# A change to a kernel

A Trainium2 kernel in raw Bass. Each change is traced through the code before it is run; then its result is given, and at the end why.

## The inputs

From the reference program:

~~~python
kernel_name = 'mk_xattn_ffn_d4_seqx_r8_f832e8'
~~~

The reference program's inputs, by name, type and shape:

~~~text
x: float32 [8, 256, 128]
ctx_768: float32 [8, 512, 96]
L0_xattn_Wq: float32 [128, 128]
L0_xattn_bq: float32 [128]
L0_xattn_Wk: float32 [96, 128]
L0_xattn_bk: float32 [128]
L0_xattn_Wv: float32 [96, 128]
L0_xattn_bv: float32 [128]
L0_xattn_Wo: float32 [128, 128]
L0_xattn_bo: float32 [128]
L0_xattn_ln_gamma: float32 [128]
L0_xattn_ln_beta: float32 [128]
L0_ffn_ln_g: float32 [128]
L0_ffn_ln_b: float32 [128]
L0_ffn_rW: float32 [128, 8]
L0_ffn_rb: float32 [8]
L0_ffn_W1: float32 [8, 128, 256]
L0_ffn_b1: float32 [8, 256]
L0_ffn_W2: float32 [8, 256, 128]
L0_ffn_b2: float32 [8, 128]
L1_xattn_W_d2v: float32 [128, 96]
L1_xattn_b_d2v: float32 [128]
L1_xattn_W_img: float32 [128, 128]
L1_xattn_b_img: float32 [128]
L1_xattn_W_txt: float32 [128, 128]
L1_xattn_b_txt: float32 [128]
L1_xattn_W_att0: float32 [64, 128]
L1_xattn_b_att0: float32 [64]
L1_xattn_W_att1: float32 [64, 128]
L1_xattn_b_att1: float32 [64]
L1_xattn_W_f1: float32 [512, 256]
L1_xattn_b_f1: float32 [512]
L1_xattn_W_f2: float32 [128, 512]
L1_xattn_b_f2: float32 [128]
L1_ffn_ln_g: float32 [128]
L1_ffn_ln_b: float32 [128]
L1_ffn_attn_w: float32 [128, 128]
L1_ffn_attn_b: float32 [128]
L1_ffn_gate_w: float32 [128, 8]
L1_ffn_w1: float32 [8, 128, 512]
L1_ffn_b1: float32 [8, 512]
L1_ffn_w2: float32 [8, 512, 128]
L1_ffn_b2: float32 [8, 128]
L1_ffn_next_w: float32 [128, 128]
L1_ffn_next_b: float32 [128]
L2_xattn_Wq: float32 [128, 512]
L2_xattn_Wk: float32 [96, 512]
L2_xattn_Wv: float32 [96, 512]
L2_xattn_Wo: float32 [512, 128]
L2_xattn_bo: float32 [128]
L2_ffn_W_Q: float32 [128, 128]
L2_ffn_W_K: float32 [128, 128]
L2_ffn_W_O: float32 [128, 128]
L2_ffn_W_inv: float32 [128, 128]
L2_ffn_V_fwd: float32 [8, 128, 64]
L2_ffn_W_fwd: float32 [8, 128, 64]
L2_ffn_U_fwd: float32 [8, 128, 64]
L2_ffn_b_fwd: float32 [8, 128]
L2_ffn_V_inv: float32 [8, 128, 64]
L2_ffn_W_inv_exp: float32 [8, 128, 64]
L2_ffn_U_inv: float32 [8, 128, 64]
L2_ffn_b_inv: float32 [8, 128]
L2_ffn_router_w1: float32 [128, 128]
L2_ffn_router_b1: float32 [128]
L2_ffn_router_w2: float32 [8, 128]
L2_ffn_router_b2: float32 [8]
L2_ffn_alpha_bi: float32 []
L2_ffn_expert_bias: float32 [8]
L3_xattn_Wq: float32 [128, 1024]
L3_xattn_Wk: float32 [96, 1024]
L3_xattn_Wv: float32 [96, 1024]
L3_xattn_Wo: float32 [1024, 128]
L3_xattn_bo: float32 [128]
L3_ffn_Wr: float32 [128, 8]
L3_ffn_br: float32 [8]
L3_ffn_W1: float32 [8, 128, 128]
L3_ffn_b1: float32 [8, 128]
L3_ffn_W2: float32 [8, 128, 128]
L3_ffn_b2: float32 [8, 128]
~~~

## The kernel

This version passes the check below. Parts that the changes do not touch are left out, as marked.

~~~python
from collections import namedtuple
from contextlib import ExitStack
import concourse.bass as bass
import numpy as np
from concourse import mybir
F32 = mybir.dt.float32
F32R = mybir.dt.float32r
BF16 = mybir.dt.bfloat16
I32 = mybir.dt.int32
ALU = mybir.AluOpType
ACT = mybir.ActivationFunctionType
AX = mybir.AxisListType
P = 128
B, T, D = 8, 256, 128
S, DC = 512, 96
N = B * T
TILES = N // P
TPB = T // P
KT = S // P
# ... lines 20 to 41 left out
    def __init__(self, engine, sem, per_turn=0):
        self.engine, self.sem, self.per_turn = engine, sem, per_turn
# ... lines 44 to 53 left out
class Scope:
# ... lines 55 to 57 left out
    def sb(self, name, shape, dtype=F32):
        return self.ctx.enter_context(self.nc.sbuf_tensor(f"{self.name}_{name}", shape, dtype))
    def ps(self, name, shape=(P, 512), dtype=F32):
        return self.ctx.enter_context(self.nc.psum_tensor(f"{self.name}_{name}_ps", list(shape), dtype))
    def sem(self, name):
        sem = self.ctx.enter_context(self.nc.semaphore(f"{self.name}_{name}"))
# ... lines 64 to 83 left out
def wait(e, sem, count):
    if not isinstance(count, int) or count > 0:
        e.wait_ge(sem, count)
# ... lines 87 to 92 left out
def bcast(ap, shape):
    return ap.to_broadcast(shape)
# ... lines 95 to 133 left out
    def gpsimd(self, e, b):
        for n in range(self.norms):
            e.wait_ge(self.var_ready, self.norms * b + n + 1)
            e.tensor_tensor(self.rstd[:, :], self.var[:, :], self.g.neg_half[:, 0:self.tiles],
                            ALU.pow).then_inc(self.rstd_ready, 1)
# ... lines 139 to 143 left out
class AllTiles:
# ... lines 145 to 162 left out
    def vector(self, e):
# ... lines 164 to 168 left out
        def statistics(norm, half):
            nonlocal done
            first = done
            for i in half_of(half):
                if norm:
                    e.wait_ge(self.outer_ready, i + 1)
                e.bn_stats(self.stats[:, i, :], source(norm, i)).then_inc(self.stats_ready, 1)
# ... lines 176 to 185 left out
        def apply(norm, half):
            out, ready = (self.outer, self.outer_ready) if norm + 1 < self.norms else (self.z, self.z_ready)
            e.wait_ge(self.rstd_ready, self.HALVES * norm + half + 1)
# ... lines 189 to 202 left out
    def gpsimd(self, e):
        for n in range(self.HALVES * self.norms):
            tiles = slice(n % self.HALVES * self.HT, (n % self.HALVES + 1) * self.HT)
            if n >= self.HALVES:
                e.wait_ge(self.outer_ready, TILES)
            e.wait_ge(self.var_ready, n + 1)
            e.tensor_tensor(self.rstd[:, tiles], self.var[:, tiles], self.g.neg_half[:, tiles],
                            ALU.pow).then_inc(self.rstd_ready, 1)
# ... lines 211 to 215 left out
def load_stage(nc, g, a):
    with ExitStack() as ctx:
        s = Scope(nc, ctx, "load")
        rows = g.ctx_rows
        turned = [s.ps(f"turned{i}") for i in range(2)]
# ... lines 221 to 224 left out
        filled = s.sem("filled")
        block = s.block()
        @block.sync
        def _(sp):
            sp.dma_start(g.const[:, :], a["constants"]).then_inc(const_loaded, 16)
            sp.dma_start(rows[:, :, :].rearrange("p (b t) d -> p b (t d)", t=KT),
                         a["ctx_768"].rearrange("b (p t) d -> p b (t d)", t=KT)).then_inc(ctx_loaded, 16)
# ... lines 232 to 236 left out
        def _(e):
            e.memset(g.neg_half[:, :], -0.5).then_inc(filled, 1)
            e.memset(g.ones[:, :], 1.0).then_inc(filled, 1)
            e.memset(g.magic[:, :], MAGIC).then_inc(filled, 1)
            e.wait_ge(filled, 3)
            e.memset(g.ctxT[DC:DC + 1, :], 1.0).then_inc(filled, 1)
            e.wait_ge(filled, 4)
        @block.tensor
        def _(e):
            e.wait_ge(const_loaded, 16 * (2 + len(g.loads_first)))
            e.wait_ge(ctx_loaded, 16)
            for b in range(B):
                if b >= 2:
                    e.wait_ge(ctx_kept, b - 1)
                for t in range(KT):
                    last = e.transpose(turned[b % 2][0:DC, t * P:(t + 1) * P], rows[:, KT * b + t, :], g.ident)
                last.then_inc(ctx_turned, 1)
            e.wait_ge(ctx_kept, B - 1)
            e.transpose(turned[0][:, 0:g.vectors_used], g.vector_rows[0:g.vectors_used, :],
                        g.ident[0:g.vectors_used, 0:g.vectors_used]).then_inc(ctx_turned, 1)
        @block.scalar
        def _(e):
            for b in range(B):
                e.wait_ge(ctx_turned, b + 1)
                e.activation(g.ctxT[0:DC, b * S:(b + 1) * S], turned[b % 2][0:DC, :], ACT.Copy).then_inc(ctx_kept, 1)
            e.wait_ge(ctx_turned, B + 1)
            e.activation(g.vectors[:, 0:g.vectors_used], turned[0][:, 0:g.vectors_used], ACT.Copy).then_inc(ctx_kept, 1)
            e.wait_ge(ctx_kept, B + 1)
def l0_attention(nc, g, a):
    HEADS, HD = 16, 8
    GROUPS, GH = 4, 4
    STEPS = GROUPS * KT
    STACK = 4 * D
    with ExitStack() as ctx:
# ... lines 271 to 280 stand in the diff
        qclamped = s.sb("q_clamped", [P, TPB])
        kscale_next = s.sb("k_scale_next", [P, KT])
        kscale = s.sb("k_scale", [P, KT])
# ... lines 284 to 297 stand in the diff
        oT = s.sb("oT", [P, T])
        y = s.sb("y", [P, TPB, D])
        stats = s.sb("y_stats", [P, TPB, 6])
# ... lines 301 to 313 stand in the diff
        m = s.sems(names)
        block = s.block()
        @block.sync
        def _(sp):
            load_weights(g, sp)
        def stacked(ap, first, step):
            parts = ap.rearrange("p t (h k d) -> p (t h) k d", k=4, d=HD)
            return parts[:, :, first:first + step + 1:step, :]
# ... lines 322 to 327 stand in the diff
                turn(b)
            turn(B - 2)
            turn(B - 1)
# ... lines 331 to 335 left out
        def _(e):
            def fix_c(b):
                wait(e, m.v_projected, b)
                e.tensor_copy(cT[:, :], g.ctxT[:, bass.ds(b * S, S)]).then_inc(m.c_fixed, 1)
            def keep_v(b, low):
                done = 12 if low else 16
                wait(e, m.pv_ready, STEPS * (b - 1) + done)
                e.wait_ge(m.v_kept, b + 1)
                h = slice(0, 12) if low else slice(12, 16)
                rows = v_rows[:, :, :].rearrange("p t (h d) -> p t h d", d=HD)[:, :, h, :]
                ones = bcast(g.ones[:, 0:1].unsqueeze(2).unsqueeze(3), list(rows.shape))
                e.tensor_tensor(v[:, :, h, 0:HD], rows, ones, ALU.mult).then_inc(m.v_low_ready if low else m.v_high_ready, 1)
            def k_low(b):
# ... lines 349 to 354 stand in the diff
            def q_norms(b):
                e.wait_ge(m.q_clamped, b + 1)
                e.tensor_tensor(qnorm[:, :], qclamped[:, :], g.neg_half[:, 0:TPB], ALU.pow).then_inc(m.q_norm_ready, 1)
# ... lines 358 to 360 left out
            def update(b):
                per_batch = lambda ap: bcast(ap.unsqueeze(1), [P, TPB, D])
# ... lines 363 to 368 left out
                e.tensor_tensor(xs, xs, y[:, :, :], ALU.add).then_inc(m.x_updated, 1)
            def turn(b):
                before, after, after_that = parts(b)
# ... lines 372 to 381 stand in the diff
                    k_scales(b + 1)
# ... lines 383 to 398 stand in the diff
            keep_v(0, False)
            turns(e, turn)
            finish(B - 1)
# ... lines 402 to 404 left out
        def _(e):
            last_item = [None, None]
            def bank(n, kind, b, i=0):
                before = last_item[n % 2]
                if before is not None:
                    kept, c, j = before
                    for sem, count in {
# ... lines 412 to 420 stand in the diff
                        e.wait_ge(sem, count)
                last_item[n % 2] = (kind, b, i)
                return work[n % 2]
            def keys(n, b):
                w = bank(n, "k", b)
                e.wait_ge(m.c_fixed, b + 1)
                for t in range(KT):
                    last = e.matmul(w[:, t * P:(t + 1) * P], cT[:, t * P:(t + 1) * P], g.l0_wk[:, :], start=True, stop=True)
                last.then_inc(m.k_projected, 1)
            def values(n, b):
                w = bank(n, "v", b)
                for t in range(KT):
                    last = e.matmul(w[:, t * P:(t + 1) * P], cT[:, t * P:(t + 1) * P], g.l0_wv[:, :], start=True, stop=True)
                last.then_inc(m.v_projected, 1)
            def tokens(n, b):
                front.tensor(e, b, bank(n, "z", b))
            def queries(n, b):
# ... lines 438 to 445 stand in the diff
                if grp == 0:
                    e.wait_ge(m.k_lo_ready, b + 1)
                for t in range(KT):
                    last = e.transpose(w[:, t * P:(t + 1) * P].bitcast(F32R), kst[:, t, grp * P:(grp + 1) * P], ident[:, :])
                last.then_inc(m.k_turned, 1)
            def turn_queries(n, b, i):
                w = bank(n, "q_turned", b, i)
                if i == 0:
                    e.wait_ge(m.q_lo_ready, b + 1)
                for j in range(2):
                    for t in range(TPB):
                        last = e.transpose(w[:, j * T + t * P:j * T + (t + 1) * P].bitcast(F32R),
                                           qst[:, t, (2 * i + j) * P:(2 * i + j + 1) * P], ident[:, :])
                last.then_inc(m.q_turned, 1)
            def turn_pv(n, b, grp):
                w = bank(n, "pv", b, grp)
                e.wait_ge(m.pv_kept, GROUPS * b + grp + 1)
                for i in range(TPB):
                    last = e.transpose(w[:, i * P:(i + 1) * P], pv[:, i * P:(i + 1) * P], g.ident)
                last.then_inc(m.pv_turned, 1)
            def turn_o(n, b):
                w = bank(n, "o", b)
                e.wait_ge(m.o_ready, GROUPS * b + GROUPS)
                for i in range(TPB):
                    last = e.transpose(w[:, i * P:(i + 1) * P], o[:, i, :], g.ident)
                last.then_inc(m.o_turned, 1)
            def output(n, b):
# ... lines 473 to 491 stand in the diff
                e.wait_ge(m.prob_ready, STEPS * b + n + 1)
                if n == 0:
                    e.wait_ge(m.v_low_ready, b + 1)
                if n == 12:
                    e.wait_ge(m.v_high_ready, b + 1)
                if t == 0:
# ... lines 498 to 504 stand in the diff
                before, after, _ = parts(b)
                last_item[:] = [("k_turned", b, 3), ("q_turned", b, 1)]
                for n in range(STEPS):
                    if n + 1 < STEPS:
                        scores(b, n + 1)
                    elif after:
                        scores(b + 1, 0)
                    if n > 0 or before:
                        weighted(b, n - 1)
                    if before and n == 1:
                        turn_pv(n, b - 1, 3)
                    if before and n == 3:
                        turn_o(n, b - 1)
                    if before and n == 4:
# ... lines 519 to 527 left out
                    if after and n == 7:
                        queries(n, b + 1)
                    if after and n in (8, 10, 11, 14):
# ... lines 531 to 537 stand in the diff
            values(2, 0)
            queries(3, 0)
            turn_keys(4, 0, 0)
# ... lines 541 to 545 left out
            scores(0, 0)
            turns(e, turn)
            weighted(B, -1)
            turn_pv(1, B - 1, 3)
            turn_o(3, B - 1)
# ... lines 551 to 565 stand in the diff
                e.activation(v_rows[:, :, :], work[0][:, :].rearrange("p (t d) -> p t d", d=D), ACT.Copy).then_inc(m.v_kept, 1)
# ... lines 567 to 585 stand in the diff
            def take_scales(b):
                wait(e, m.prob_ready, STEPS * b)
                e.wait_ge(m.k_scale_next, b + 1)
                e.activation(kscale[:, :], kscale_next[:, :], ACT.Copy).then_inc(m.k_scale_ready, 1)
            def exps(b, n):
# ... lines 591 to 634 stand in the diff
        def _(e):
            norm_steps = Steps(e, m.steps, front.steps)
            def norm(b):
# ... lines 638 to 660 stand in the diff
                e.tensor_copy(high, repeated(qn[:, :, :])).then_inc(m.q_hi_ready, 1)
                e.wait_ge(m.q_hi_ready, b + 1)
                e.tensor_tensor(low, repeated(qn[:, :, :]), high, ALU.subtract).then_inc(m.q_lo_ready, 1)
            def keep_kS(b, grp, w):
                e.wait_ge(m.k_turned, GROUPS * b + grp + 1)
                wait(e, m.scores_ready, STEPS * (b - 1) + 4 * grp + 4)
                e.tensor_copy(kS[:, grp, :], work[w][:, :].bitcast(F32R)).then_inc(m.kS_ready, 1)
# ... lines 668 to 677 stand in the diff
                e.tensor_copy(pv[:, :], pvps[grp % 2][:, 0:T]).then_inc(m.pv_kept, 1)
            def divide(b, grp, w):
                e.wait_ge(m.pv_turned, GROUPS * b + grp + 1)
                heads = work[w][:, 0:T].rearrange("p (i j d) -> p i j d", i=TPB, d=32)
                e.reciprocal(rsum[:, :, :], heads[:, :, :, HD]).then_inc(m.rsum_ready, 1)
                e.wait_ge(m.rsum_ready, GROUPS * b + grp + 1)
                if grp == 0:
                    wait(e, m.o_turned, b)
                e.tensor_tensor(o[:, :, 32 * grp:32 * grp + 32].rearrange("p i (j d) -> p i j d", d=HD),
                                heads[:, :, :, 0:HD], bcast(rsum[:, :, :].unsqueeze(3), [P, TPB, GH, HD]),
# ... lines 688 to 697 stand in the diff
                e.wait_ge(m.y_stats, 2 * TPB * b + TPB)
                e.memset(front.held[:, :], 0.0)
                for i in range(TPB):
# ... lines 701 to 707 left out
                                    ALU.subtract, ALU.mult).then_inc(m.y_ready, 1)
            def turn(b):
                before, after, _ = parts(b)
# ... lines 711 to 723 stand in the diff
                            add_qp(b - 1)
                    if n == 6:
                        if before:
                            norm_y(b - 1)
                        if after:
# ... lines 729 to 734 stand in the diff
                            keep_kS(b + 1, 0, 0)
                            clamp_q(b + 1)
# ... lines 737 to 744 left out
                    if n == 13:
                        keep_pv(b, 2)
                        if after:
                            keep_qS(b + 1, 0, 0)
                    if n == 14:
# ... lines 750 to 765 stand in the diff
            keep_kS(0, 2, 1)
            keep_kS(0, 3, 0)
            keep_qS(0, 1, 1)
            turns(e, turn)
            keep_pv(B - 1, 3)
# ... lines 771 to 773 left out
def l0_ffn(nc, g, a):
# ... lines 775 to 777 left out
    CHUNKS = TILES // CT
    with ExitStack() as outer:
        so = Scope(nc, outer, "l0f")
        logits = so.sb("logits", [P, TILES, E])
        gate = so.sb("gate", [P, TILES, E])
# ... lines 783 to 785 left out
        with ExitStack() as ctx:
# ... lines 787 to 790 left out
            zT = s.sb("zT", [P, N])
            m = s.sems(["x_updated", "z_kept", "logits_ready", "logits_kept", "z_hi_ready", "z_lo_ready"])
            block = s.block()
            def router(e, n):
                e.wait_ge(m.z_kept, n + 1)
                for t in range(front.BANK * n, front.BANK * (n + 1)):
                    e.matmul(lps[:, t * E:(t + 1) * E], zT[:, t * P:(t + 1) * P], g.l0_rw[:, :], start=True, stop=False)
# ... lines 798 to 800 left out
            def _(e):
                front.vector(e)
                for n in range(front.BANKS):
                    tokens = slice(n * CT * P, (n + 1) * CT * P)
                    e.wait_ge(m.z_kept, n + 1)
                    e.tensor_copy(z_hi[:, tokens], zT[:, tokens]).then_inc(m.z_hi_ready, 1)
                    e.wait_ge(m.z_hi_ready, n + 1)
                    e.tensor_tensor(z_lo[:, tokens], zT[:, tokens], z_hi[:, tokens], ALU.subtract).then_inc(m.z_lo_ready, 1)
                e.wait_ge(m.z_lo_ready, front.BANKS)
            @block.gpsimd
            def _(e):
                front.gpsimd(e)
                e.wait_ge(front.outer_ready, TILES)
# ... lines 814 to 823 left out
            def _(e):
# ... lines 825 to 829 left out
                e.activation(logits[:, :, :], lps[:, 0:TILES * E].rearrange("p (i e) -> p i e", e=E),
                             ACT.Copy).then_inc(m.logits_kept, 1)
        with ExitStack() as ctx:
# ... lines 833 to 881 left out
            def _(e):
                e.wait_ge(m.shifted, 1)
                e.activation(w[1][:, :, :], w[0][:, :, :], ACT.Exp).then_inc(m.exped, 1)
                e.wait_ge(m.gate_turned, 1)
                e.activation(gateT[:, :], turn[0:E, :], ACT.Copy).then_inc(m.gateT_ready, 1)
# ... lines 887 to 1001 left out
def split_heads(nc, g, name, wide, weights, z):
    (z_hi, z_lo) = z
    with ExitStack() as scope:
        s = Scope(nc, scope, name)
        front = AllTiles(s, g)
# ... lines 1007 to 1023 left out
        def _(e):
            for n in range(front.BANKS):
                e.wait_ge(front.z_turned, n + 1)
                e.activation(z_hi[:, n * 4 * P:(n + 1) * 4 * P], zps[n][:, :], ACT.Copy).then_inc(m.z_hi_ready, 1)
# ... lines 1028 to 1035 left out
def wide_attention(nc, g, name, HEADS, z, wq, wk, wv, wo, bo):
    HD = 64
    SCALE = HD ** -0.5
    C = HEADS // 2
    UNITS = 4
    (z_hi, z_lo), (wq_hi, wq_lo), (wk_hi, wk_lo), (wv_hi, wv_lo) = z, wq, wk, wv
    with ExitStack() as scope:
# ... lines 1043 to 1054 left out
        prob = [s.sb(f"prob{i}", [P, S]) for i in range(2 * UNITS)]
        pT = [s.sb(f"probT{i}", [P, KT, 2, T]) for i in range(2)]
        oT = s.sb("oT", [P, C, T])
        sps = s.ps("scores", (P, UNITS * 512))
        tps = [s.ps(f"turned{i}") for i in range(2)]
        work = [s.ps(f"work{i}") for i in range(2)]
# ... lines 1061 to 1098 left out
        def _(e):
# ... lines 1100 to 1120 left out
            def scores(b, c):
# ... lines 1122 to 1124 left out
                for i in range(TPB):
                    queries = slice(i * P, (i + 1) * P)
                    wait(e, m.exp_ready, UNITS * (n - 1) + 2 * i + 2)
                    for k, (q, key) in enumerate(((q_hi, k_hi), (q_hi, k_lo), (q_lo, k_hi))):
                        for h in range(2):
                            rows = slice(HD * h, HD * h + HD)
                            last = e.matmul(bank(2 * i + h), q[rows, queries], key[rows, :], start=k == 0, stop=k == 2,
                                            tile_position=(HD * h, 0))
# ... lines 1133 to 1205 left out
        def _(e):
            def keep_q(n):
                e.wait_ge(m.q_projected, n + 1)
                wait(e, m.scores_ready, 2 * n)
                e.activation(q_hi[:, :], work[0][:, 0:T], ACT.Copy, scale=SCALE).then_inc(m.q_hi_ready, 1)
            def keep_k(n):
                e.wait_ge(m.k_projected, n + 1)
                wait(e, m.scores_ready, 2 * n)
                e.activation(k_hi[:, :], work[1][:, :], ACT.Copy).then_inc(m.k_hi_ready, 1)
# ... lines 1215 to 1218 left out
            def exps(b, c, u):
# ... lines 1220 to 1223 left out
                e.activation(prob[at][:, :], bank(u), ACT.Exp, bias=nmax[:, at:at + 1],
                             accum_out=rsum[:, at:at + 1]).then_inc(m.exp_ready, 1)
# ... lines 1226 to 1259 left out
        def _(e):
# ... lines 1261 to 1264 left out
            def k_low(n):
                e.wait_ge(m.k_hi_ready, n + 1)
                e.tensor_tensor(k_lo[:, :], work[1][:, :], k_hi[:, :], ALU.subtract).then_inc(m.k_lo_ready, 1)
# ... lines 1268 to 1333 left out
def l1_ffn(nc, g, a):
# ... lines 1335 to 1338 left out
    NT = PAIR * MB
    TURNS = E // PAIR
    W = MB * P
    with ExitStack() as outer:
# ... lines 1343 to 1353 left out
        with ExitStack() as ctx:
            s = Scope(nc, ctx, "l1f_front")
            front = AllTiles(s, g, order=[m * E + x for x in range(E) for m in range(MB)], twice=True)
            zT = [s.sb(f"zT{i}", [P, NT * P]) for i in range(2)]
            zps = [s.ps(f"z{i}") for i in range(2)]
            xps = [s.ps(f"xa{i}") for i in range(2)]
            m = s.sems(["zT_ready", "xa_ready", "xaT_ready"])
# ... lines 1361 to 1510 left out
def l2_ffn(nc, g, a):
    C = 4
    CT = 4
    W = CT * P
    TURNS = TILES // CT
    LO = 32
    with ExitStack() as outer:
# ... lines 1518 to 1528 left out
        with ExitStack() as ctx:
            s = Scope(nc, ctx, "l2f_front")
            front = AllTiles(s, g)
            zT = [s.sb(f"zT{i}", [P, W]) for i in range(2)]
            hT = [[s.sb(f"hT{r}{i}", [P, W]) for i in range(2)] for r in range(2)]
            ones = s.sb("ones", [P, T])
            zero = s.sb("zero", [P, D])
            ident = s.sb("ident", [P, P], F32R)
            G = 2 * TILES
            scale = s.sb("scale", [P, G])
# ... lines 1539 to 1548 left out
            m = s.sems(["zT_ready", "q_ready", "q_kept", "k_ready", "cum_kept", "iq_ready", "iq_kept", "h_ready",
                        "h_kept", "ic_ready", "ic_kept", "logits_ready", "shifted_ready", "ex_ready", "steps",
                        "scale_ready", "filled", "zeroed", "w_hi_ready", "w_st_ready", "w_turned", "wT_kept_act",
                        "wT_kept_dve", "ident_ready", "split_hi", "split_lo", "b_ready"])
# ... lines 1553 to 1729 left out
        with ExitStack() as ctx:
# ... lines 1731 to 1738 left out
            oT = s.sb("oT", [P, W])
# ... lines 1740 to 1743 left out
            ups = s.ps("update")
            m = s.sems(["hi_ready", "lo_ready", "xv_ready", "xv_kept", "yw_ready", "xy_kept", "wb_ready", "prod_ready",
                        "prod_used", "o_ready", "oT_kept", "y_ready", "x_updated"])
            STEPS = 2 * C
# ... lines 1748 to 1854 left out
def l3_ffn(nc, g, a):
    K = 2
    with ExitStack() as outer:
        so = Scope(nc, outer, "l3f")
        zT = so.sb("zT", [P, N])
# ... lines 1860 to 1869 left out
            sps = s.ps("scores")
# ... lines 1871 to 2004 left out
        turned = [s.ps(f"turned{i}") for i in range(4)]
        m = s.sems(["zeroed", "summed", "total_ready", "scale_ready", "thr_ready", "low_ready", "q_ready",
                    "turned", "kept"])
# ... lines 2008 to 2066 left out
def activation_scales(nc, g, name, groups, scales):
    G = len(groups)
# ... lines 2069 to 2073 left out
        turned = s.ps("turned")
        spread = s.ps("spread")
        m = s.sems(["zeroed", "part_ready", "turned", "top_ready", "step_ready", "spread", "scale_ready"])
# ... lines 2077 to 2100 left out
def quantised_projection(nc, g, name, src, rows, weight, dst, top, step, inverse, wstep, bias, mean=None):
    with ExitStack() as ctx:
# ... lines 2103 to 2106 left out
        ps = [s.ps(f"y{i}") for i in range(2)]
# ... lines 2108 to 2127 left out
        def _(e):
            e.wait_ge(m.scale_ready, 1)
            def turn(u):
                for p in range(U):
                    wait(e, m.qx_ready, U * u)
                    e.activation(shifted[p][:, :], src[0:rows, bass.ds((U * u + p) * S, S)], ACT.Identity,
                                 scale=inverse[0:rows, :], bias=g.magic[0:rows, :]).then_inc(m.shifted_ready, 1)
# ... lines 2135 to 2147 left out
def l1_attention(nc, g, a):
    FT = 4
    INV_SQRT = 1.0 / np.sqrt(D)
    with ExitStack() as outer:
# ... lines 2152 to 2158 left out
        CTX, Z, VIS, IMG, FUSED, HID = range(6)
# ... lines 2160 to 2162 left out
        zT = so.sb("zT", [P, N])
# ... lines 2164 to 2172 left out
        loaded = so.sem("raw_loaded")
# ... lines 2174 to 2210 left out
        with ExitStack() as ctx:
# ... lines 2212 to 2214 left out
            UNITS = U * TPB
            sc = s.sb("out_scales", [P, 3])
# ... lines 2217 to 2228 left out
            prob = [s.sb(f"prob{k}", [P, S]) for k in range(UNITS)]
# ... lines 2230 to 2320 left out
            def _(e):
# ... lines 2322 to 2327 left out
                def keep_k(u, r, p):
                    e.wait_ge(m.kT_projected, pair(u, r, p) + 1)
                    wait(e, m.scores_ready, unit(u, r, TPB * p) - R * UNITS + TPB)
                    e.activation(kT[r][p][:, :], kT_ps[:, :], ACT.Identity, scale=sc[:, r:r + 1],
                                 bias=g.l1_batt[r][:, 0:1]).then_inc(m.kT_kept, 1)
# ... lines 2333 to 2337 left out
                def exps(u, r, k):
# ... lines 2339 to 2341 left out
                    e.activation(prob[k][:, :], sps[k % TPB][:, :], ACT.Exp, scale=INV_SQRT, bias=nmax[:, n:n + 1],
                                 accum_out=rsum[:, n:n + 1]).then_inc(m.exp_ready, 1)
# ... lines 2344 to 2375 left out
            def _(e):
# ... lines 2377 to 2394 left out
                def scores(u, r, k):
# ... lines 2396 to 2442 left out
        with ExitStack() as ctx:
            s = Scope(nc, ctx, "l1a_f1")
            sc = s.sb("out_scale", [P, 1])
# ... lines 2446 to 2456 left out
            def _(e):
                e.activation(shift_a[:, :], avg[:, :], ACT.Identity, scale=inverse[:, FUSED:FUSED + 1], bias=g.magic[:, :]).then_inc(m.avg_shifted, 1)
                e.wait_ge(m.bias_ready, FT)
                def turn(u):
                    for p in range(U):
                        wait(e, m.quantised, U * u)
                        e.activation(shift[p][:, :], zT[:, bass.ds((U * u + p) * T, T)], ACT.Identity,
                                     scale=inverse[:, FUSED:FUSED + 1], bias=g.magic[:, :]).then_inc(m.shifted, 1)
                    for p in range(U):
                        for k in range(FT):
                            wait(e, m.h_ready, U * u + p + 1)
                            e.activation(hid[:, k, bass.ds((U * u + p) * T, T)], hps[p][:, k * T:(k + 1) * T], ACT.Relu,
                                         scale=sc[:, :], bias=f1_bias[:, k, bass.ds(U * u + p, 1)]).then_inc(m.h_kept, 1)
                first_and_rest(e, B // U, turn)
            @block.vector
            def _(e):
                e.tensor_tensor(sc[:, :], step[:, FUSED:FUSED + 1], w("f1"), ALU.mult).then_inc(m.scale_ready, 1)
# ... lines 2474 to 2505 left out
        with ExitStack() as ctx:
            s = Scope(nc, ctx, "l1a_f2")
            sc = s.sb("out_scale", [P, 1])
# ... lines 2509 to 2515 left out
            def _(e):
                def turn(u):
                    for p in range(U):
                        wait(e, m.quantised, U * u)
                        e.activation(shift[p][:, :, :], hid[:, :, bass.ds((U * u + p) * T, T)], ACT.Identity,
                                     scale=inverse[:, HID:HID + 1], bias=g.magic[:, :]).then_inc(m.shifted, 1)
                first_and_rest(e, B // U, turn)
            @block.vector
            def _(e):
                e.tensor_tensor(sc[:, :], step[:, HID:HID + 1], w("f2"), ALU.mult).then_inc(m.scale_ready, 1)
                e.wait_ge(m.scale_ready, 1)
                def turn(u):
                    for p in range(U):
# ... lines 2529 to 2532 left out
                        e.tensor_tensor(xs, xs, bcast(g.l1_bf2[:, :].unsqueeze(1), [P, TPB, D]), ALU.add).then_inc(m.x_biased, 1)
# ... lines 2534 to 2555 left out
def weights_stage(nc, g, a, load=False):
    with ExitStack() as ctx:
        s = Scope(nc, ctx, "weights")
        ps = [s.ps(f"turned{i}") for i in range(2)]
        turned = s.sem("turned")
# ... lines 2561 to 2567 left out
        def _(e):
            e.wait_ge(g.weights_loaded, 16 * len(g.loads))
            for n, (dst, src) in enumerate(g.to_turn):
# ... lines 2571 to 2573 left out
                e.transpose(ps[n % 2][0:cols, 0:rows], src, g.ident[0:rows, 0:rows]).then_inc(turned, 1)
        @block.scalar
        def _(e):
            for n, (dst, src) in enumerate(g.to_turn):
                rows, cols = src.shape
                e.wait_ge(turned, n + 1)
                e.activation(dst, ps[n % 2][0:cols, 0:rows], ACT.Copy).then_inc(kept, 1)
# ... lines 2581 to 2591 left out
def build(nc, a, stages=None):
    with ExitStack() as ctx, ExitStack() as for_l3, ExitStack() as for_l2, ExitStack() as for_l0, ExitStack() as for_turning:
# ... lines 2594 to 2598 left out
        def loaded(name, shape, src, first=False):
            t = keep("w_" + name, shape)
            (g.loads_first if first else g.loads).append((t[tuple(slice(None) for _ in shape)], src))
            return t
# ... lines 2603 to 2607 left out
        g.ones = keep("ones", [P, P])
        g.neg_half = keep("neg_half", [P, TILES])
        g.magic = keep("magic", [P, 1])
        g.ident = g.const[:, C_ID:C_ID + P]
# ... lines 2612 to 2615 left out
        def row(v):
            return a[v].unsqueeze(0)
        def rows(v):
            return a[v].unsqueeze(0).to_broadcast([P, a[v].shape[0]])
# ... lines 2620 to 2670 left out
        g.l3_br = loaded("l3_br", [1, E], row("L3_ffn_br"))
# ... lines 2672 to 2679 left out
        g.l2_rb1 = columns((row("L2_ffn_router_b1"), 0))
        g.l2_rb2 = loaded("l2_rb2", [P, E], rows("L2_ffn_router_b2"))
        g.l2_eb = loaded("l2_eb", [P, E], rows("L2_ffn_expert_bias"))
        g.l2_alpha = loaded("l2_alpha", [P, 1], a["L2_ffn_alpha_bi"].unsqueeze(0).to_broadcast([P, 1]))
# ... lines 2684 to 2698 left out
                g.loads.append((t[at:at + E, :], a[w]))
            g.l2_b.append(t)
        life.append(for_l0)
# ... lines 2702 to 2710 stand in the diff
        g.l0_lnb = columns((row("L0_ffn_ln_b"), 0))
        g.l0_rw = loaded("l0_rw", [D, E], a["L0_ffn_rW"])
        g.l0_rb = loaded("l0_rb", [1, E], row("L0_ffn_rb"))
# ... lines 2714 to 2748 left out
~~~

## The check

Each version is built for the chip and then run in the instruction-level simulator with its race detector on. The run must end, and the outputs must be finite and agree with the reference within bounds. A version can fail by a data race, a semaphore race, a deadlock, NaN or inf, wrong values, a read of memory that it has not written, or a refusal by the build. The simulator fills memory that was never written with NaN and refuses most reads of bytes that still belong to an earlier tile.

## Change 1, to the kernel above

~~~diff
--- before.py
+++ after.py
@@ -271,10 +271,10 @@
         s = Scope(nc, ctx, "l0a")
         front = Front(s, g)
         ident = s.sb("ident", [P, P], F32R)
-        zero = s.sb("zero", [P, GH * T])
         zT = s.sb("zT", [P, T])
         cT = s.sb("cT", [DC + 1, S])
-        square = s.sb("square", [P, KT + TPB, D])
+        k_square = s.sb("k_square", [P, KT, D])
+        q_square = s.sb("q_square", [P, TPB, D])
         ksum = s.sb("k_sumsq", [P, KT])
         qsum = s.sb("q_sumsq", [P, TPB])
         kclamped = s.sb("k_clamped", [P, KT])
@@ -284,14 +284,15 @@
         qnorm = s.sb("q_norm", [P, TPB])
         k_rows = s.sb("k_rows", [P, KT, D])
         v_rows = s.sb("v_rows", [P, KT, D])
-        qp = s.sb("qp", [P, TILES, D])
+        qp = s.sb("qp", [P, TPB, D])
+        residual = s.sb("residual", [P, TPB, D])
         qn = s.sb("qn", [P, TPB, D])
         kst = s.sb("k_stacked", [P, KT, STACK], F32R)
         qst = s.sb("q_stacked", [P, TPB, STACK], F32R)
         kS = s.sb("kS", [P, GROUPS, S], F32R)
-        qS = s.sb("qS", [P, GROUPS, GH, T], F32R)
+        qS = s.sb("qS", [P, GROUPS, T], F32R)
         v = s.sb("v", [P, KT, HEADS, 32])
-        prob = [s.sb(f"prob{i}", [P, GH * T]) for i in range(2)]
+        prob = [s.sb(f"prob{i}", [P, GH, T]) for i in range(4)]
         pv = s.sb("pv", [P, T])
         rsum = s.sb("rsum", [P, TPB, GH])
         o = s.sb("o", [P, TPB, D])
@@ -301,13 +302,13 @@
         mv = s.sb("y_mean_var", [P, TPB, 2])
         yvar = s.sb("y_var", [P, TPB])
         yrstd = s.sb("y_rstd", [P, TPB])
-        sc = [s.ps(f"scores{i}", (P, 2 * 512)) for i in range(2)]
+        sc = s.ps("scores", (P, GH * 512))
         pvps = [s.ps(f"pv{i}") for i in range(2)]
         work = [s.ps(f"work{i}") for i in range(2)]
-        names = ["filled", "v_padded", "zeroed", "c_fixed", "zT_ready", "k_projected", "v_projected", "q_projected",
-                 "k_kept", "v_kept", "qp_ready", "k_squared", "q_squared", "k_clamped", "q_clamped",
+        names = ["v_padded", "ident_ready", "c_fixed", "zT_ready", "k_projected", "v_projected", "q_projected",
+                 "k_kept", "v_kept", "qp_ready", "k_squared", "q_squared", "k_summed", "q_summed", "residual_ready", "k_clamped", "q_clamped",
                  "k_scale_next", "k_scale_ready", "q_norm_ready", "k_hi_ready", "k_lo_ready", "qn_ready", "q_hi_ready",
-                 "q_lo_ready", "k_turned", "q_turned", "kS_ready", "qS_ready_dve", "qS_ready_act", "v_low_ready",
+                 "q_lo_ready", "k_turned", "q_turned", "kS_ready", "qS_ready", "v_low_ready",
                  "v_high_ready", "scores_ready", "prob_ready", "pv_ready", "pv_kept", "pv_turned", "rsum_ready",
                  "o_ready", "o_turned", "oT_ready", "out_ready", "y_kept", "y_stats", "yvar_ready", "yrstd_ready", "y_ready",
                  "x_updated", "steps"]
@@ -322,6 +323,8 @@
         def repeated(ap):
             x = ap.rearrange("p t (h d) -> p (t h) d", d=HD)
             return bcast(x.unsqueeze(2), [P, x.shape[1], 2, HD])
+        def step_scores(n):
+            return sc[:, :].rearrange("p (j x) -> p j x", x=512)[:, :, n % 2 * T:n % 2 * T + T]
         def turns(e, turn):
             turn(0)
             with e.Fori(1, B - 2) as b:
@@ -349,6 +352,18 @@
                 e.wait_ge(m.k_hi_ready, b + 1)
                 e.tensor_tensor(stacked(kst[:, :, :], 1, 2), repeated(k_rows[:, :, :]), stacked(kst[:, :, :], 0, 2),
                                 ALU.subtract).then_inc(m.k_lo_ready, 1)
+            def square_k(b):
+                e.wait_ge(m.k_kept, b + 1)
+                wait(e, m.k_summed, b)
+                e.tensor_tensor(k_square[:, :, :], k_rows[:, :, :], k_rows[:, :, :], ALU.mult).then_inc(m.k_squared, 1)
+            def square_q(b):
+                e.wait_ge(m.qp_ready, b + 1)
+                wait(e, m.q_summed, b)
+                e.tensor_tensor(q_square[:, :, :], qp[:, :, :], qp[:, :, :], ALU.mult).then_inc(m.q_squared, 1)
+            def keep_residual(b):
+                wait(e, m.y_kept, b)
+                e.tensor_tensor(residual[:, :, :], qp[:, :, :], bcast(g.l0_bo[:, :].unsqueeze(1), [P, TPB, D]),
+                                ALU.add).then_inc(m.residual_ready, 1)
             def k_scales(b):
                 e.wait_ge(m.k_clamped, b + 1)
                 e.tensor_tensor(kscale_next[:, :], kclamped[:, :], g.neg_half[:, 0:KT], ALU.pow).then_inc(m.k_scale_next, 1)
@@ -372,10 +387,12 @@
                 if before:
                     keep_v(b, False)
                 if after:
+                    square_k(b + 1)
                     front.gpsimd(e, b + 1)
+                    k_low(b + 1)
                     if after_that:
                         fix_c(b + 2)
-                    k_low(b + 1)
+                keep_residual(b)
                 if before:
                     finish(b - 1)
                 if after:
@@ -383,16 +400,18 @@
                 if before:
                     update(b - 1)
                 if after:
+                    square_q(b + 1)
                     q_norms(b + 1)
                     keep_v(b + 1, True)
-            e.memset(zero[:, :], 0.0).then_inc(m.filled, 1)
             e.memset(v[:, :, :, :], 0.0).then_inc(m.v_padded, 1)
             fix_c(0)
-            front.gpsimd(e, 0)
             e.wait_ge(m.v_padded, 1)
             e.memset(v[:, :, :, HD:HD + 1], 1.0).then_inc(m.v_padded, 1)
+            front.gpsimd(e, 0)
+            square_k(0)
             k_low(0)
             k_scales(0)
+            square_q(0)
             q_norms(0)
             fix_c(1)
             keep_v(0, True)
@@ -412,9 +431,9 @@
                             "k": ((m.k_kept, c + 1),),
                             "v": ((m.v_kept, c + 1),),
                             "z": ((m.zT_ready, c + 1),),
-                            "q": ((m.qp_ready, c + 1), (m.q_squared, TPB * c + TPB)),
+                            "q": ((m.qp_ready, c + 1),),
                             "k_turned": ((m.kS_ready, GROUPS * c + j + 1),),
-                            "q_turned": ((m.qS_ready_dve, 3 * (2 * c + j + 1)), (m.qS_ready_act, 2 * c + j + 1)),
+                            "q_turned": ((m.qS_ready, 2 * c + j + 1),),
                             "pv": ((m.o_ready, GROUPS * c + j + 1),),
                             "o": ((m.oT_ready, c + 1),),
                             "out": ((m.y_kept, c + 1),)}[kept]:
@@ -438,8 +457,7 @@
                 w = bank(n, "q", b)
                 e.wait_ge(m.zT_ready, b + 1)
                 for i in range(TPB):
-                    e.matmul(w[:, i * P:(i + 1) * P], zT[:, i * P:(i + 1) * P], g.l0_wq[:, :], start=True, stop=False)
-                    last = e.matmul(w[:, i * P:(i + 1) * P], g.ones[0:1, 0:P], g.l0_bq[:, :], start=False, stop=True)
+                    last = e.matmul(w[:, i * P:(i + 1) * P], zT[:, i * P:(i + 1) * P], g.l0_wq[:, :], start=True, stop=True)
                 last.then_inc(m.q_projected, 1)
             def turn_keys(n, b, grp):
                 w = bank(n, "k_turned", b, grp)
@@ -473,19 +491,18 @@
                 w = bank(n, "out", b)
                 e.wait_ge(m.oT_ready, b + 1)
                 for i in range(TPB):
-                    e.matmul(w[:, i * P:(i + 1) * P], oT[:, i * P:(i + 1) * P], g.l0_wo[:, :], start=True, stop=False)
-                    last = e.matmul(w[:, i * P:(i + 1) * P], g.ones[0:1, 0:P], g.l0_bo[:, :], start=False, stop=True)
+                    last = e.matmul(w[:, i * P:(i + 1) * P], oT[:, i * P:(i + 1) * P], g.l0_wo[:, :], start=True, stop=True)
                 last.then_inc(m.out_ready, 1)
             def scores(b, n):
                 grp, t = divmod(n, KT)
                 wait(e, m.prob_ready, STEPS * b + n - 1)
                 if t == 0:
                     e.wait_ge(m.kS_ready, GROUPS * b + grp + 1)
-                    e.wait_ge(m.qS_ready_dve, 3 * (2 * b + grp // 2 + 1))
-                    e.wait_ge(m.qS_ready_act, 2 * b + grp // 2 + 1)
-                for half in range(2):
-                    last = e.matmul(sc[n % 2][:, half * 512:half * 512 + 512], kS[:, grp, t * P:(t + 1) * P],
-                                    qS[:, grp, 2 * half:2 * half + 2, :], start=True, stop=True)
+                    e.wait_ge(m.qS_ready, 2 * b + grp // 2 + 1)
+                for j in range(GH):
+                    rows = slice(32 * j, 32 * j + 32)
+                    last = e.matmul(step_scores(n)[:, j, :], kS[rows, grp, t * P:(t + 1) * P], qS[rows, grp, :],
+                                    start=True, stop=True, tile_position=(32 * j, 0))
                 last.then_inc(m.scores_ready, 1)
             def weighted(b, n):
                 grp, t = divmod(n % STEPS, KT)
@@ -498,7 +515,7 @@
                     wait(e, m.pv_kept, GROUPS * b + grp - 1)
                 for j in range(GH):
                     last = e.matmul(pvps[grp % 2][32 * j:32 * j + 32, 0:T], v[:, t, GH * grp + j, :],
-                                    prob[n % 2][:, j * T:(j + 1) * T], start=t == 0, stop=t == KT - 1,
+                                    prob[n % 4][:, j, :], start=t == 0, stop=t == KT - 1,
                                     tile_position=(0, 32 * j))
                 last.then_inc(m.pv_ready, 1)
             def turn(b):
@@ -531,7 +548,7 @@
                         turn_keys(n, b + 1, (8, 10, 11, 14).index(n))
                     if after and n in (12, 15):
                         turn_queries(n, b + 1, (12, 15).index(n))
-            e.wait_ge(m.zeroed, 1)
+            e.wait_ge(m.ident_ready, 1)
             e.wait_ge(m.v_padded, 2)
             keys(0, 0)
             tokens(1, 0)
@@ -551,15 +568,6 @@
             output(4, B - 1)
         @block.scalar
         def _(e):
-            def keep_k(b):
-                e.wait_ge(m.k_projected, b + 1)
-                wait(e, m.k_lo_ready, b)
-                e.activation(k_rows[:, :, :], work[0][:, :].rearrange("p (t d) -> p t d", d=D), ACT.Copy).then_inc(m.k_kept, 1)
-            def square_k(b, t):
-                if t == 0:
-                    e.wait_ge(m.k_kept, b + 1)
-                    wait(e, m.k_clamped, b)
-                e.activation(square[:, t, :], k_rows[:, t, :], ACT.Square, accum_out=ksum[:, t:t + 1]).then_inc(m.k_squared, 1)
             def keep_v(b):
                 e.wait_ge(m.v_projected, b + 1)
                 wait(e, m.v_high_ready, b)
@@ -567,19 +575,6 @@
             def keep_z(b):
                 e.wait_ge(front.z_turned, b + 1)
                 e.activation(zT[:, :], work[1][:, 0:T], ACT.Copy).then_inc(m.zT_ready, 1)
-            def keep_q(b):
-                e.wait_ge(m.q_projected, b + 1)
-                e.activation(qp[:, bass.ds(TPB * b, TPB), :], work[1][:, 0:T].rearrange("p (i d) -> p i d", d=D),
-                             ACT.Copy).then_inc(m.qp_ready, 1)
-                wait(e, m.q_clamped, b)
-                for i in range(TPB):
-                    e.activation(square[:, KT + i, :], work[1][:, i * P:(i + 1) * P], ACT.Square,
-                                 accum_out=qsum[:, i:i + 1]).then_inc(m.q_squared, 1)
-            def keep_qS(b, i, w):
-                e.wait_ge(m.q_turned, 2 * b + i + 1)
-                wait(e, m.scores_ready, STEPS * (b - 1) + 8 * i + 8)
-                e.activation(qS[96:128, 2 * i:2 * i + 2, 3, :], work[w][96:128, :].bitcast(F32R).rearrange("p (g q) -> p g q", q=T),
-                             ACT.Copy).then_inc(m.qS_ready_act, 1)
             def keep_o(b):
                 e.wait_ge(m.o_turned, b + 1)
                 e.activation(oT[:, :], work[1][:, 0:T], ACT.Copy).then_inc(m.oT_ready, 1)
@@ -591,44 +586,23 @@
                 if n == 0:
                     e.wait_ge(m.k_scale_ready, b + 1)
                 e.wait_ge(m.scores_ready, STEPS * b + n + 1)
-                wait(e, m.pv_ready, STEPS * b + n - 1)
-                e.activation(prob[n % 2][:, :], sc[n % 2][:, :], ACT.Exp, scale=kscale[:, n % KT:n % KT + 1]).then_inc(m.prob_ready, 1)
+                wait(e, m.pv_ready, STEPS * b + n - 3)
+                e.activation(prob[n % 4][:, :, :], step_scores(n), ACT.Exp, scale=kscale[:, n % KT:n % KT + 1]).then_inc(m.prob_ready, 1)
             def turn(b):
                 before, after, _ = parts(b)
                 for n in range(STEPS):
                     exps(b, n)
-                    if n == 0 and before:
-                        keep_qS(b, 1, 1)
-                    if n == 1 and after:
-                        keep_k(b + 1)
-                    if n == 2 and after:
-                        square_k(b + 1, 0)
-                        square_k(b + 1, 1)
                     if n == 3 and after:
                         keep_v(b + 1)
                     if n == 4 and before:
                         keep_o(b - 1)
-                    if n == 5 and after:
-                        square_k(b + 1, 2)
-                        square_k(b + 1, 3)
                     if n == 6 and after:
                         keep_z(b + 1)
-                    if n == 8 and after:
-                        keep_q(b + 1)
-                    if n == 13 and after:
-                        keep_qS(b + 1, 0, 0)
                     if n == 15 and after:
                         take_scales(b + 1)
-            keep_k(0)
-            for t in range(KT):
-                square_k(0, t)
             keep_z(0)
             keep_v(0)
-            keep_q(0)
             take_scales(0)
-            e.wait_ge(m.zeroed, 1 + GROUPS)
-            keep_qS(0, 0, 1)
-            keep_qS(0, 1, 1)
             turns(e, turn)
             keep_o(B - 1)
         @block.vector
@@ -638,23 +612,38 @@
                 norm_steps.begin(b)
                 front.vector(e, b, norm_steps)
                 norm_steps.end()
+            def keep_k(b):
+                e.wait_ge(m.k_projected, b + 1)
+                wait(e, m.k_squared, b)
+                wait(e, m.k_lo_ready, b)
+                e.tensor_copy(k_rows[:, :, :], work[0][:, :].rearrange("p (t d) -> p t d", d=D)).then_inc(m.k_kept, 1)
+            def keep_q(b):
+                e.wait_ge(m.q_projected, b + 1)
+                wait(e, m.residual_ready, b)
+                e.tensor_tensor(qp[:, :, :], work[1][:, 0:T].rearrange("p (i d) -> p i d", d=D),
+                                bcast(g.l0_bq[:, :].unsqueeze(1), [P, TPB, D]), ALU.add).then_inc(m.qp_ready, 1)
             def k_high(b):
                 e.wait_ge(m.k_kept, b + 1)
                 wait(e, m.k_turned, GROUPS * b)
                 e.tensor_copy(stacked(kst[:, :, :], 0, 2), repeated(k_rows[:, :, :])).then_inc(m.k_hi_ready, 1)
             def clamp_k(b):
-                e.wait_ge(m.k_squared, KT * b + KT)
+                e.wait_ge(m.k_squared, b + 1)
+                e.tensor_reduce(ksum[:, :], k_square[:, :, :], AX.X, ALU.add).then_inc(m.k_summed, 1)
+                e.wait_ge(m.k_summed, b + 1)
                 wait(e, m.k_scale_ready, b)
                 e.tensor_scalar(kclamped[:, :], ksum[:, :], 1e-24, float(HD), ALU.max, ALU.mult).then_inc(m.k_clamped, 1)
             def clamp_q(b):
-                e.wait_ge(m.q_squared, TPB * b + TPB)
+                e.wait_ge(m.q_squared, b + 1)
+                e.tensor_reduce(qsum[:, :], q_square[:, :, :], AX.X, ALU.add).then_inc(m.q_summed, 1)
+                e.wait_ge(m.q_summed, b + 1)
+                wait(e, m.q_norm_ready, b)
                 e.tensor_scalar(qclamped[:, :], qsum[:, :], 1e-24, None, ALU.max).then_inc(m.q_clamped, 1)
             def split_q(b):
                 e.wait_ge(m.q_norm_ready, b + 1)
                 e.wait_ge(m.qp_ready, b + 1)
                 wait(e, m.q_turned, 2 * b)
                 for i in range(TPB):
-                    e.tensor_scalar(qn[:, i, :], qp[:, TPB * b + i, :], qnorm[:, i:i + 1], None, ALU.mult).then_inc(m.qn_ready, 1)
+                    e.tensor_scalar(qn[:, i, :], qp[:, i, :], qnorm[:, i:i + 1], None, ALU.mult).then_inc(m.qn_ready, 1)
                 e.wait_ge(m.qn_ready, TPB * b + TPB)
                 high = qst[:, :, :].rearrange("p t (h k d) -> p (t h) k d", k=4, d=HD)[:, :, 0:2, :]
                 low = qst[:, :, :].rearrange("p t (h k d) -> p (t h) k d", k=4, d=HD)[:, :, 2:4, :]
@@ -668,10 +657,8 @@
             def keep_qS(b, i, w):
                 e.wait_ge(m.q_turned, 2 * b + i + 1)
                 wait(e, m.scores_ready, STEPS * (b - 1) + 8 * i + 8)
-                for j in range(3):
-                    rows = slice(32 * j, 32 * j + 32)
-                    e.tensor_copy(qS[rows, 2 * i:2 * i + 2, j, :],
-                                  work[w][rows, :].bitcast(F32R).rearrange("p (g q) -> p g q", q=T)).then_inc(m.qS_ready_dve, 1)
+                e.tensor_copy(qS[:, 2 * i:2 * i + 2, :],
+                              work[w][:, :].bitcast(F32R).rearrange("p (g q) -> p g q", q=T)).then_inc(m.qS_ready, 1)
             def keep_pv(b, grp):
                 e.wait_ge(m.pv_ready, STEPS * b + KT * (grp + 1))
                 wait(e, m.pv_turned, GROUPS * b + grp)
@@ -688,10 +675,11 @@
                                 ALU.mult).then_inc(m.o_ready, 1)
             def add_qp(b):
                 e.wait_ge(m.out_ready, b + 1)
+                e.wait_ge(m.residual_ready, b + 1)
                 if isinstance(b, int):
                     wait(e, m.x_updated, 3 * b)
-                e.tensor_tensor(y[:, :, :], work[0][:, 0:T].rearrange("p (i d) -> p i d", d=D),
-                                qp[:, bass.ds(TPB * b, TPB), :], ALU.add).then_inc(m.y_kept, 1)
+                e.tensor_tensor(y[:, :, :], work[0][:, 0:T].rearrange("p (i d) -> p i d", d=D), residual[:, :, :],
+                                ALU.add).then_inc(m.y_kept, 1)
                 e.wait_ge(m.y_kept, b + 1)
                 for i in range(TPB):
                     e.bn_stats(stats[:, i, :], y[:, i, :]).then_inc(m.y_stats, 1)
@@ -711,13 +699,16 @@
                 for n in range(STEPS):
                     if n == 0 and before:
                         keep_qS(b, 1, 1)
-                    if n == 1 and before:
-                        keep_pv(b - 1, 3)
+                    if n == 1:
+                        if before:
+                            keep_pv(b - 1, 3)
+                        if after:
+                            keep_k(b + 1)
                     if n == 2 and before:
                         divide(b - 1, 3, 1)
                     if n == 3 and after:
+                        norm(b + 1)
                         k_high(b + 1)
-                        norm(b + 1)
                     if n == 5:
                         keep_pv(b, 0)
                         if before:
@@ -729,6 +720,8 @@
                             clamp_k(b + 1)
                     if n == 7:
                         divide(b, 0, 0)
+                    if n == 8 and after:
+                        keep_q(b + 1)
                     if n == 9:
                         keep_pv(b, 1)
                         if after:
@@ -750,16 +743,14 @@
                         divide(b, 2, 1)
                     if n == 15 and after:
                         keep_kS(b + 1, 3, 0)
-            e.tensor_copy(ident[:, :], g.ident).then_inc(m.zeroed, 1)
+            e.tensor_copy(ident[:, :], g.ident).then_inc(m.ident_ready, 1)
             norm(0)
+            keep_k(0)
             k_high(0)
             clamp_k(0)
-            e.wait_ge(m.filled, 1)
-            for grp in range(GROUPS):
-                e.tensor_copy(qS[:, grp, :, :].rearrange("p j q -> p (j q)"), zero[:, :]).then_inc(m.zeroed, 1)
+            keep_q(0)
             clamp_q(0)
             split_q(0)
-            e.wait_ge(m.zeroed, 1 + GROUPS)
             keep_kS(0, 0, 0)
             keep_qS(0, 0, 1)
             keep_kS(0, 1, 0)
@@ -2702,9 +2693,9 @@
         g.l0_wk = biased("l0_wk", "L0_xattn_Wk", "L0_xattn_bk", D)
         g.l0_wv = biased("l0_wv", "L0_xattn_Wv", "L0_xattn_bv", D)
         g.l0_wq = loaded("l0_wq", [D, D], a["L0_xattn_Wq"], True)
-        g.l0_bq = loaded("l0_bq", [1, D], row("L0_xattn_bq"), True)
+        g.l0_bq = loaded("l0_bq", [P, D], rows("L0_xattn_bq"), True)
         g.l0_wo = loaded("l0_wo", [D, D], a["L0_xattn_Wo"], True)
-        g.l0_bo = loaded("l0_bo", [1, D], row("L0_xattn_bo"), True)
+        g.l0_bo = loaded("l0_bo", [P, D], rows("L0_xattn_bo"), True)
         g.l0_gamma = loaded("l0_gamma", [P, D], rows("L0_xattn_ln_gamma"), True)
         g.l0_beta = loaded("l0_beta", [P, D], rows("L0_xattn_ln_beta"), True)
         g.l0_lng = columns((row("L0_ffn_ln_g"), 0))
~~~

### Trace

1. The hunks, in order:
   - Buffers: `zero` goes. `square` splits into `k_square` and `q_square`. `qp` shrinks to `[P, TPB, D]` and `residual` is new. `qS` becomes `[P, GROUPS, T]`. `prob` goes from two to four.
   - PSUM: two `(P, 2*512)` score tensors become one `sc` of `(P, GH*512)`, four banks.
   - Semaphores: `filled`, `zeroed` and the two `qS_ready_*` go. `ident_ready`, `k_summed`, `q_summed`, `residual_ready` and `qS_ready` come.
   - `step_scores(n)` views `sc`, columns `n % 2 * T` of each bank.
   - gpsimd: `square_k`, `square_q` and `keep_residual` are added, and the turn is reordered.
   - tensor: bias matmuls go, `scores` is row tiled, `prob[n % 4]`.
   - scalar: loses `keep_k`, `keep_q`, the squares and `keep_qS`. `exps` uses the new view.
   - vector: gains `keep_k`, `keep_q` and the reductions. `norm` comes before `k_high`.
   - Weights: `l0_bq` and `l0_bo` become `[P, D]` by `rows(...)`.

2. Space. PSUM is 4 + 2 + 2 = 8 banks, as before. Per partition, `prob` adds 8 KiB, `qS` loses 12 KiB, `zero` loses 4 KiB, and `qp` shrinks from 16 tiles to 2. SBUF falls.

3. Bias operands. `rows` broadcasts the DRAM vector over 128 partitions, and `g.l0_bq[:, :].unsqueeze(1)` repeats it over TPB. `keep_q` has one PSUM input and one SBUF input on the Vector engine, within the Trainium skill's PSUM page limit of one tensor input from PSUM. `keep_residual` on gpsimd is SBUF only. The load count is unchanged, and the tensor block of `load_stage` waits for all first loads.

4. `k_rows` and `k_square`. Can `keep_k(b+1)` overwrite `k_rows` too soon? It waits `k_squared` and `k_lo_ready` at b+1, so both gpsimd readers of batch b are finished. `k_high` is a Vector reader, and `k_low` waits for it by `k_hi_ready`. `square_k(b+1)` waits `k_summed` b+1. `clamp_k` waits its own sum before reading `ksum`. All closed.

5. `qp` and `residual`. `keep_residual(b)` prints no wait on `qp_ready`. Does anything order it? `square_q(b)` ran earlier on gpsimd with `e.wait_ge(m.qp_ready, b + 1)`: in the prologue for batch 0, in turn b-1 otherwise. The next `keep_q(b+1)` waits `residual_ready` b+1. `square_q(b)` was passed through `clamp_q`, and `split_q` waits `qn_ready`. `residual` is rewritten only after `y_kept` reaches b, so `add_qp(b-1)` has read it. Closed.

6. Deadlock, prologue. gpsimd now does `front.gpsimd(0)` before `square_k(0)`. Vector does `norm(0)`, `keep_k(0)`, `k_high(0)`, `clamp_k(0)`. PE releases `keys(0,0)` after `ident_ready` 1 and `v_padded` 2, both early. `values(2,0)` needs `k_kept` 1, then `turn_keys` needs `k_lo_ready` 1 and `v_kept` 1, both reachable. `keep_q(0)`, `square_q(0)`, `clamp_q(0)`, `q_norms(0)`, `split_q(0)` form a chain without a back edge.

7. Deadlock, middle turn b=3. Vector at n=1 does `keep_k(4)`, releasing `square_k(4)`, then `front.gpsimd(4)`. At n=3 `norm(4)` comes first, matching gpsimd, then `k_high(4)` releases `k_low(4)`. `keep_residual(3)` needs `y_kept` 3, from `add_qp(2)` at n=5, which needs `residual_ready` 3 from turn 2. `keep_q(4)` at n=8 needs `residual_ready` 4, given by `keep_residual(3)`. No cycle in the printed lines; the place of `keys` in the PE turn is left out.

8. `prob` slots. `exps(b,n)` waits `pv_ready` 16b + n - 3, so weighted n-4, the last reader of slot `n % 4`, is complete. At b=0, n=4 the count is 1. Correct, and `weighted` reads `prob[n % 4]`.

9. Row tiles. Head j of a group takes rows 32j to 32j+31 of both `kS` and `qS`, since each head has 4*8 = 32 stacked columns. `tile_position=(32 * j, 0)` matches the start partition. The four row tiles of one step write `step_scores(n)[:, j, :]`, four different banks, so they do not meet one another. `start=True` with `stop=True` needs no bits from the other half of the bank.

10. The two step halves. `step_scores(n)` splits `sc` with `x=512` and takes `n % 2 * T`. One bank is 512 fp32, so step n even has columns 0 to 255 of banks 0 to 3, and step n odd has columns 256 to 511 of the same four banks. The old kernel used `sc[n % 2]`, disjoint bank pairs. Does any wait keep the PE out of a bank while the Scalar engine reads it?

11. Run it at b=0. `scores(0,0)` waits nothing on `prob_ready`. `scores(0,1)` waits for `STEPS * b + n - 1` = 0, which `wait` skips. After `scores_ready` 1, `exps(0,0)` reads columns 0 to 255 of banks 0 to 3, all partitions. Meanwhile the PE at n=0 issues `scores(b, 1)`, writing columns 256 to 511 of those banks, all partitions. With n=8, `scores(0,8)` waits `prob_ready` 7, so `exps` 6 is complete, while `exps` 7 may be reading. At b=7, n=15, the count 126 likewise leaves `exps(7,14)`, the 127th, unordered.

12. Does another wait close it? Before `scores(n+1)` the PE passed `weighted(n-2)`, which asks `prob_ready` only for step n-2. `kS_ready` and `qS_ready` concern SBUF. The exp of step n is started by `scores_ready` n+1, which precedes `scores(n+1)`, so the two run together in the ordinary schedule. The Trainium skill's PSUM page states that a TensorE write and a ScalarE access of one bank and quadrant collide even at disjoint columns, and that guarding must go by bank and quadrant, not by address. This suspicion stays open as a fault.

13. Weighing. SBUF hand-overs, counts and shapes close. The remaining fault is the PE writing one half of each score bank while the Scalar engine reads the other half, on nearly every step from the first. The byte addresses are disjoint, so a check by bytes alone would let it through. A bank-level check should report it first, as a PSUM bank conflict.

Verdict before the run: it fails with a data race (chance of passing: 35 in 100).

### Result

The version failed with a data race.

~~~text
PsumBankConflict: PSUM bank conflict (core 0): Activation READ(l0a_scores_ps) and the earlier PE WRITE(l0a_scores_ps) both use PSUM bank 0, partitions 0-31, and nothing orders them: the earlier instruction is PE instruction #74 and engine Activation is only synchronized with PE instructions through #73.
Prior Instruction I-450 :  PE Matmult out=[dt.float32@l0a_scores_ps_set+256:[[2048, 128], [1, 256]]] in=[dt.float32r@l0a_qS_set:[[1024, 32], [1, 256]], dt.float32r@l0a_kS_set+128:[[2048, 32], [1, 128]]] start_tensor_calc=True stop_tensor_calc=True tile_size=(32, 128) tile_position=(0, 0) 
Current Instruction I-1480 : ACT Activation wait:S[l0a_scores_ready]>=1 out=[dt.float32@l0a_prob0_set:[[1024, 128], [1, 1024]]] in=[dt.float32@l0a_scores_ps_set:[[2048, 128], [512, 4], [1, 256]], 0, dt.float32@l0a_k_scale_set:[[4, 128], [1, 1]], 0] func=ActivationFunctionType.Exp  update:S[l0a_prob_ready]++1
~~~

## Trying a fix

Steps 10 to 12 found this. I-450 is the first matmul of `scores(0, 1)`, at +256 with tile_position=(0, 0); I-1480 is `exps(0, 0)`. PE #73 ends step 0. The count `STEPS * b + n - 1` must become `STEPS * b + n`, since both steps share all four banks.

~~~diff
--- before.py
+++ after.py
@@ -496,5 +496,5 @@
             def scores(b, n):
                 grp, t = divmod(n, KT)
-                wait(e, m.prob_ready, STEPS * b + n - 1)
+                wait(e, m.prob_ready, STEPS * b + n)
                 if t == 0:
                     e.wait_ge(m.kS_ready, GROUPS * b + grp + 1)
~~~

Before step n the PE now waits until the exp of step n-1 has left the banks, across batch borders too. That exp needs `weighted` only through step n-5, and the PE has passed n-3, so no cycle shows; `take_scales` hangs on nothing later in PE order. The row tiles keep one bank each. The risk is PE order in left-out lines, where `keep_v` or `keep_z` may wait for a later projection, or a hidden second fault. Chance of passing: 83 in 100.

The patched version passed the check.

The run confirms that the one count closes the conflict and that no deadlock or second fault shows; the patched version was not run on a chip. The wait is a cure, and with four shared banks no less order would do. It gives up the overlap of one step's score matmuls with the exp before it, so the two column halves no longer double-buffer. Row tiles and four `prob` tensors stay. The doubt about left-out PE lines ended with the pass.

## Why change 1 failed

The deciding rule is the Trainium skill's PSUM page: two engines on one bank and quadrant collide even at disjoint columns.

The wait itself did not change: it covers the exp of step n-2, never that of n-1. In the passing kernel `sc[n % 2]` gave neighbouring steps separate bank pairs, and that protected it.

A run on the chip would be harmed if they overlap: error 1004 and wrong values in the read (not run).

The trace in hindsight. The forecast was right. Steps 10 to 12 decided it, and they hold. The recount holds: at b=7, n=15 the wait is 126, and `exps(7,14)` is the 127th. Step 7 rested on the left-out place of `keys` in the PE turn. The failing run stopped at the first score steps, so it does not settle that doubt; the patched version keeps that order and ran to the end, so no deadlock lay there. The trace named no second fault, and none showed.

To carry over. When a change puts double-buffered PSUM halves into the same bank and quadrant, check that a wait orders the matmul of the next step after the other engine's read of the previous one; disjoint columns do not separate them.
